# A change to a kernel

A Trainium2 kernel in raw Bass. Each change is traced through the code before it is run; then its result is given, and at the end why.

## The inputs

From the reference program:

~~~python
kernel_name = 'mk_perceiver_d2_seqx_r4_09e98b'
~~~

The reference program's inputs, by name, type and shape:

~~~text
x: float32 [8, 64, 256]
ctx_1024: float32 [8, 1024, 256]
fside_Bx16xSxS2_0: float32 [8, 16, 64, 1024]
L0_xattn_Wq: float32 [256, 256]
L0_xattn_Wk: float32 [256, 256]
L0_xattn_Wv: float32 [256, 256]
L0_xattn_Wo: float32 [256, 256]
L0_xattn_W1: float32 [1024, 256]
L0_xattn_b1: float32 [1024]
L0_xattn_W2: float32 [256, 1024]
L0_xattn_b2: float32 [256]
L0_xattn_g1: float32 [256]
L0_xattn_be1: float32 [256]
L0_xattn_g2: float32 [256]
L0_xattn_be2: float32 [256]
L0_attn_Ww: float32 [256, 256]
L0_attn_Wr: float32 [256, 256]
L0_attn_decay: float32 [4]
L0_attn_log_alpha: float32 [4]
L0_ffn_Wg: float32 [8, 256, 1024]
L0_ffn_Wu: float32 [8, 256, 1024]
L0_ffn_Wd: float32 [8, 1024, 256]
L1_xattn_Wq: float32 [256, 1024]
L1_xattn_Wkv: float32 [256, 2048]
L1_xattn_Wout: float32 [1024, 256]
L1_xattn_bout: float32 [256]
L1_attn_W_qkv: float32 [768, 256]
L1_attn_W_proj: float32 [256, 256]
L1_attn_b_proj: float32 [256]
L1_attn_ln_gamma: float32 [256]
L1_attn_ln_beta: float32 [256]
L1_attn_spatial_centers: float32 [256, 2]
L1_ffn_Wr: float32 [8, 256]
L1_ffn_br: float32 [8]
L1_ffn_W1: float32 [8, 1024, 256]
L1_ffn_b1: float32 [8, 1024]
L1_ffn_W2: float32 [8, 256, 1024]
L1_ffn_b2: float32 [8, 256]
~~~

## The kernel

This version passes the check below. Parts that the changes do not touch are left out, as marked.

~~~python
import numpy as np
import concourse.bass as bass
from concourse import mybir
from concourse.alu_op_type import AluOpType as ALU
F32 = mybir.dt.float32
F32R = mybir.dt.float32r
ACT = mybir.ActivationFunctionType
AX = mybir.AxisListType
P = 128
B, S, D = 8, 64, 256
TOK = B * S
NT = TOK // P
KC = D // P
KEYS = 1024
KT = KEYS // P
H, DK = 16, 16
FF, FC = 1024, 8
NEXP = 8
MH, MD = 4, 64
LEVELS = 6
XH, XD = 16, 64
GRP, GI = 8, 8
GM = KEYS // S
EPS = 1e-5
BIG = 1e30
def const_layout():
    p = np.arange(P)[:, None]
    c = np.arange(P)[None, :]
    c8 = np.arange(8)[None, :]
    i, j = c, p
    same = (i // S) == (j // S)
    parts = {
        "ident": (p == c),
        "head8": (p // DK == c8),
        "pair32": (p // 64 == np.arange(32)[None, :] // DK),
        "pick64": (p % 64 == np.arange(64)[None, :]),
        "half2": ((p % 32) // DK == np.arange(2)[None, :]),
        "group": np.where(p % GI == c % GI, 0.0, -BIG),
        "upper": same & (i > j),
        "dist": np.where(same & (i > j), i - j, 0),
        "low0": same & (p % 2 == 1) & (c == p - 1),
        "first": np.broadcast_to(8.0 - c8, (P, 8)),
        "rowsel": np.concatenate([np.broadcast_to(p == e, (P, P)) for e in range(NEXP)], 1),
    }
    for k in range(LEVELS):
        s = 2 ** k
        parts[f"up{k}"] = (i // (2 * s) == j // (2 * s)) & (i // s % 2 == 1) & (j // s % 2 == 0)
    at, where, cols = 0, {}, []
    for name, a in parts.items():
        a = np.asarray(a, np.float32)
        where[name] = (at, at + a.shape[1])
        at += a.shape[1]
        cols.append(a)
    return where, np.concatenate(cols, 1)
CONST_AT, CONST = const_layout()
NVEC = 8
V_B2, V_G2, V_BE2, V_BOUT, V_BPROJ, V_LNG, V_LNB, V_RBR = range(NVEC)
class Chain:
    def __init__(self, eng, sem):
        self.eng, self.sem, self.base, self.n = eng, sem, 0, 0
    def add(self, ins):
        self.n += 1
        return ins.then_inc(self.sem, 1)
    def sync(self):
        self.eng.wait_ge(self.sem, self.base + self.n)
    def step(self, ins):
        self.add(ins)
        self.sync()
    def enter(self, i, per):
        self.before, self.per = self.base + self.n, per
        self.base, self.n = i * per + self.before, 0
    def leave(self, times):
        assert self.n == self.per, self.n
        self.base, self.n = self.before + times * self.per, 0
def perceiver(nc, A, out):
    sems = {}
    def sem(name):
        if name not in sems:
            sems[name] = nc.alloc_semaphore(name)
        return sems[name]
    def sb(name, *shape):
        return nc.alloc_sbuf_tensor(name, [P, *shape], F32)
# ... lines 83 to 88 left out
    aT = sb("aT", KC, TOK)
# ... lines 90 to 93 left out
    xnT_h = nc.alloc_sbuf_tensor("xnT_h", [P, KC, TOK], F32R)
    xnT_l = nc.alloc_sbuf_tensor("xnT_l", [P, KC, TOK], F32R)
    arena_base = nc.sbuf_base
    arena = sb("arena", 36000)
    PS = nc.alloc_psum_tensor("PS", [P, 8, 512], F32)
    def C(name):
        a, b = CONST_AT[name]
        return consts[:, a:b]
    class Carve:
        def __init__(self, at=0):
            self.at = at
        def __call__(self, *shape):
            n = int(np.prod(shape))
            v = arena[:, self.at:self.at + n]
            self.at += n
            assert self.at <= 36000, self.at
            if len(shape) == 1:
                return v
            names = "abcd"[:len(shape)]
            return v.rearrange(f"p ({' '.join(names)}) -> p {' '.join(names)}",
                               **{k: s for k, s in zip(names[1:], shape[1:])})
    def carve_r(carve, name, *shape):
        t = nc.alloc_sbuf_tensor_at(name, [P, *shape], F32R, offset=arena_base + 4 * carve.at)
        carve.at += int(np.prod(shape))
        assert carve.at <= 36000, carve.at
        return t
    def wide(ap):
        return ap.bitcast(F32)
    def bank(n, k=1):
        return PS[:, n:n + k, :].rearrange("p a b -> p (a b)")
    def bcast(ap, axis, shape):
        return ap.unsqueeze(axis).to_broadcast([ap.shape[0], *shape])
    def settle(eng, name):
        eng.sem_inc(sem(f"waited_{name}"), 1)
    stats = small[:, 0:24].rearrange("p (t s) -> p t s", t=NT)
    mv = small[:, 24:32].rearrange("p (t s) -> p t s", t=NT)
# ... lines 130 to 136 left out
    pT = ca(4, KT, P)
    rsum0, nmax0, rinv0 = ca(8), ca(8), ca(4)
    ca.at = after_w
    ring = ca(8, KEYS)
    ctxT0 = hT[:].rearrange("p a b -> p (a b)")[:, 0:KC * KEYS].rearrange("p (k n) -> p k n", k=KC)
    v0 = hT[:].rearrange("p a b -> p (a b)")[:, KC * KEYS:].rearrange("p (k n) -> p k n", k=KT)
    ctx_h, ctx_l = carve_r(ca, "ctx_h", KC, KEYS), carve_r(ca, "ctx_l", KC, KEYS)
    kT_h, kT_l = carve_r(ca, "kT_h", KC, KEYS), carve_r(ca, "kT_l", KC, KEYS)
    qz_h, qz_l = carve_r(ca, "qz_h", KC, 8, S), carve_r(ca, "qz_l", KC, 8, S)
    q_h, q_l = carve_r(ca, "q_h", KC, TOK), carve_r(ca, "q_l", KC, TOK)
    wk_h, wk_l = carve_r(ca, "wk_h", KC, D), carve_r(ca, "wk_l", KC, D)
# ... lines 148 to 150 left out
    rdiag = ca(4, 32)
    osel, osel2 = ca(S), ca(S)
# ... lines 153 to 155 left out
    MT, IT, T, TT, CT, X = (cb(MH, NT, P) for _ in range(6))
# ... lines 157 to 160 left out
    CW = 6 * P
# ... lines 162 to 168 left out
    U = cd(KC, XH, TOK)
# ... lines 170 to 210 left out
    def ln_act(act, k):
        act.wait_ge(sem("ln_var"), k)
        act.activation(std, var_eps, ACT.Sqrt).then_inc(sem("ln_std"), 1)
    def tr_pe(pe, k, src, b0=0):
        pe.wait_ge(sem("tr_src"), k)
        for kc in range(KC):
            for t in range(NT):
                last = pe.transpose(PS[:, b0 + kc, t * P:(t + 1) * P],
                                    src[:, t, kc * P:(kc + 1) * P], C("ident"))
            last.then_inc(sem("tr_ps"), 1)
    def tr_dve(dve, k, dst, b0=0, affine=None):
        dve.wait_ge(sem("tr_ps"), 2 * k - 1)
        if affine:
            dve.tensor_scalar(dst[:, 0], bank(b0), cols[:, 0:1], cols[:, 2:3], ALU.mult,
                              ALU.add).then_inc(sem("tr_sb"), 1)
        else:
            dve.tensor_copy(dst[:, 0], bank(b0)).then_inc(sem("tr_sb"), 1)
    def tr_act(act, k, dst, b0=0, affine=None):
        act.wait_ge(sem("tr_ps"), 2 * k)
        if affine:
            act.activation(dst[:, 1], bank(b0 + 1), ACT.Identity, scale=cols[:, 1:2],
                           bias=cols[:, 3:4]).then_inc(sem("tr_sb"), 1)
        else:
            act.copy(dst[:, 1], bank(b0 + 1)).then_inc(sem("tr_sb"), 1)
    def split_act(act, k, b0=0):
        act.wait_ge(sem("tr_ps"), 2 * k)
        for kc in range(KC):
            act.copy(xnT_h[:, kc], bank(b0 + kc)).then_inc(sem("tr_h"), 1)
    def split_dve(dve, n, b0=0):
        for kc in range(KC):
            dve.wait_ge(sem("tr_h"), 2 * n + kc - 1)
            dve.tensor_tensor(xnT_l[:, kc], bank(b0 + kc), wide(xnT_h[:, kc]), ALU.subtract)\
               .then_inc(sem("tr_l"), 1)
    def mm3(pe, out, a, b, start=True, stop=True):
        pe.matmul(out, a[0], b[0], start=start, stop=False)
        pe.matmul(out, a[0], b[1], start=False, stop=False)
        return pe.matmul(out, a[1], b[0], start=False, stop=stop)
    def tok_mm(pe, lhsT, rhs, b0, s, n=D):
        kk = lhsT.shape[1]
        for t in range(NT):
            for k in range(kk):
                last = pe.matmul(PS[:, b0 + t // 2, (t % 2) * D:(t % 2) * D + n],
                                 lhsT[:, k, t * P:(t + 1) * P], rhs[:, k, 0:n],
                                 start=k == 0, stop=k == kk - 1)
            if t % 2:
                last.then_inc(s, 1)
    def two(ap, i):
        return ap[:, 2 * i:2 * i + 2, :].rearrange("p a b -> p (a b)")
    def vec(i):
        return bcast(vecs[:, i, :], 1, (2, D))
    def pair(ap, i):
        return ap[:, 2 * i:2 * i + 2, :]
    def bankpair(b):
        return PS[:, b, :].rearrange("p (a b) -> p a b", a=2)
    with nc.Block() as block:
        @block.sync
        def _(sp):
            sp.dma_start(x_tok[:], A["x"].rearrange("(t p) d -> p t d", p=P)).then_inc(sem("in_x"), 16)
            sp.dma_start(consts[:], A["consts"]).then_inc(sem("in_const"), 16)
            def w_in(dst, src, s):
                sp.dma_start(dst, src.rearrange("(k p) n -> p k n", p=P)).then_inc(sem(s), 16)
# ... lines 272 to 274 left out
            with sp.Fori(0, B) as b:
                sp.wait_ge(sem("a_cl"), b * 2 + 1)
                settle(sp, "sp")
                sp.dma_start(ctxT0, A["ctxT"][bass.ds(b, 1)].rearrange("a (k p) n -> p (a k) n", p=P))\
                  .then_inc(sem("a_ctx_in"), 16)
                for u in range(8):
                    sp.wait_ge(sem("a_tps"), b * 16 + 2 * u + 3)
                    settle(sp, "sp")
                    sp.dma_start(ring[:, u, :],
                                 A["bias"][bass.ds(b, 1), 2 * u:2 * u + 2].rearrange("a h q k -> (a h q) k"))\
                      .then_inc(sem(f"a_bias_in{u}"), 16)
            sp.wait_ge(sem("a_ot"), 2 * B + 1)
            w_in(wo0, A["wo0"], "in_wo0")
            w_in(w1_0, A["w1_0"], "in_w12")
# ... lines 289 to 333 left out
        def _(pe):
            pe.sem_inc(sem("a_tps"), 16)
            for e2 in range(2):
                pe.sem_inc(sem(f"f_wfree{e2}"), 1)
            pe.sem_inc(sem("d_sim"), 1)
            pe.sem_inc(sem("d_w"), 1)
            pe.sem_inc(sem("c_dn"), 4)
            pe.sem_inc(sem("f_dn"), 4)
            pe.wait_ge(sem("in_const"), 16)
            tr_pe(pe, 1, xn_tok)
            pe.wait_ge(sem("in_wq0"), 16)
            pe.wait_ge(sem("tr_sb"), 2)
            for mo in range(KC):
                for ki in range(KC):
                    last = pe.matmul(bank(2 + mo), wq0[:, ki, mo * P:(mo + 1) * P], xnT[:, ki],
                                     start=ki == 0, stop=ki == KC - 1)
                last.then_inc(sem("a_qps"), 1)
            def keys(b):
                pe.wait_ge(sem("a_cl"), b * 2 + 3)
                for n in range(4):
                    mo, half = n // 2, n % 2
                    if n < 2:
                        pe.wait_ge(sem(f"a_tev{n}"), (b - 1) * 8 + 7)
                    else:
                        pe.wait_ge(sem("a_kl"), b * 4 + n - 1)
                    for ki in range(KC):
                        w, c = slice(mo * P, (mo + 1) * P), slice(half * 512, (half + 1) * 512)
                        last = mm3(pe, bank(4 + half), (wk_h[:, ki, w], wk_l[:, ki, w]),
                                   (ctx_h[:, ki, c], ctx_l[:, ki, c]), ki == 0, ki == KC - 1)
                    last.then_inc(sem("a_kps"), 1)
            def batch(b, last_batch=False):
                def scores(u):
                    if u % 4 == 0:
                        pe.wait_ge(sem("a_kl"), b * 4 + (2 if u < 4 else 4))
                    pe.wait_ge(sem("a_z"), b * 8 + u + 1)
                    kc, j = u // 4, u % 4
                    q = [t[:, kc, 2 * j:2 * j + 2, :].rearrange("p a b -> p (a b)") for t in (qz_h, qz_l)]
                    for half in range(2):
                        c = slice(half * 512, (half + 1) * 512)
                        last = mm3(pe, bank(2 * (u % 2) + half), q, (kT_h[:, kc, c], kT_l[:, kc, c]))
                    last.then_inc(sem("a_s"), 1)
                def transposes(u):
                    pe.wait_ge(sem("a_exp"), b * 8 + u + 1)
                    for g in range(2):
                        if u == 0:
                            pe.wait_ge(sem("a_vev"), b * 4 + 3 + g)
                        elif u == 6 and not last_batch:
                            pe.wait_ge(sem("a_kl"), b * 4 + 7 + g)
                        else:
                            pe.wait_ge(sem(f"a_tev{g}"), b * 8 + u + 1)
                        for c in range(4):
                            last = pe.transpose(PS[:, 4 + g, c * P:(c + 1) * P],
                                                ring[:, u, (4 * g + c) * P:(4 * g + c + 1) * P], C("ident"))
                        last.then_inc(sem("a_tps"), 1)
                def weighted(kc):
                    for g in range(2):
                        pe.wait_ge(sem(f"a_tev{g}"), b * 8 + 4 * kc + 5)
                    pe.wait_ge(sem("a_ot"), b * 2 + kc + 1)
                    for kt in range(KT):
                        for j in range(4):
                            pe.matmul(PS[32 * j:32 * j + 32, 6, 0:P],
                                      v0[:, kt, kc * P + 32 * j:kc * P + 32 * j + 32],
                                      pT[:, j, kt, :], start=kt == 0, stop=kt == KT - 1)
                    pe.wait_ge(sem("a_rl"), b * 2 + kc + 1)
                    for j in range(4):
                        last = pe.matmul(PS[32 * j:32 * j + 32, 7, 0:S], rdiag[:, j, :], C("pick64"),
                                         start=True, stop=True)
                    last.then_inc(sem("a_pv"), 1)
                pe.wait_ge(sem("a_qz"), b + 1)
                scores(0)
                scores(1)
                pe.wait_ge(sem("a_kl"), b * 4 + 4)
                for n in range(4):
                    if n < 2:
                        pe.wait_ge(sem(f"a_tev{n}"), b * 8 + 1)
                    else:
                        pe.wait_ge(sem("a_vev"), b * 4 + n - 1)
                    for kt in (2 * n, 2 * n + 1):
                        for ki in range(KC):
                            c = slice(kt * P, (kt + 1) * P)
                            last = mm3(pe, PS[:, 4 + n % 2, (kt % 2) * D:(kt % 2 + 1) * D],
                                       (ctx_h[:, ki, c], ctx_l[:, ki, c]), (wv_h[:, ki], wv_l[:, ki]),
                                       ki == 0, ki == KC - 1)
                    last.then_inc(sem("a_vps"), 1)
                for u in range(2, 8):
                    scores(u)
                    transposes(u - 2)
                    if u == 5:
                        weighted(0)
                if not last_batch:
                    keys(b + 1)
                transposes(6)
                transposes(7)
                weighted(1)
            pe.wait_ge(sem("a_wkv"), 2)
            pe.wait_ge(sem("a_cl"), 3)
            for n in range(4):
                if n >= 2:
                    pe.wait_ge(sem("a_kl"), n - 1)
                for ki in range(KC):
                    w, c = slice((n // 2) * P, (n // 2 + 1) * P), slice((n % 2) * 512, (n % 2 + 1) * 512)
                    last = mm3(pe, bank(4 + n % 2), (wk_h[:, ki, w], wk_l[:, ki, w]),
                               (ctx_h[:, ki, c], ctx_l[:, ki, c]), ki == 0, ki == KC - 1)
                last.then_inc(sem("a_kps"), 1)
            with pe.Fori(0, B - 1) as b:
                batch(b)
            batch(B - 1, last_batch=True)
            pe.wait_ge(sem("in_wo0"), 16)
            pe.wait_ge(sem("a_ot"), 2 * B + 1)
            tok_mm(pe, aT, wo0, 0, sem("a2_o"))
            tr_pe(pe, 2, tmp_tok, 4)
            pe.wait_ge(sem("in_w12"), 32)
            pe.wait_ge(sem("tr_sb"), 4)
            for c in range(FC):
# ... lines 448 to 461 left out
            for h in range(MH):
                r = slice(64 * (h % 2), 64 * (h % 2) + 64)
                for t in range(NT):
                    wk_t = wkT[r, h // 2, 2 * t:2 * t + 2, :].rearrange("p a b -> p (a b)")
# ... lines 466 to 513 left out
                def down(s):
                    pe.wait_ge(sem("c_hl"), i * 16 + s + 1)
                    for t in range(NT):
                        tk = slice(t * P, (t + 1) * P)
                        last = mm3(pe, PS[:, 4 + t, 0:D], (h_h[:, s % 4, tk], h_l[:, s % 4, tk]),
                                   (w_h[:, s % 4, 4 * P:], w_l[:, s % 4, 4 * P:]), False, False)
                    last.then_inc(sem("c_dn"), 1)
# ... lines 521 to 541 left out
            def q_mm(c):
                if c >= 2:
                    pe.wait_ge(sem("d_qa"), c - 1)
                    pe.wait_ge(sem("d_qd"), c - 1)
                for ki in range(KC):
                    last = pe.matmul(bank(c % 2), wq1[:, ki, c * P:(c + 1) * P], xnT[:, ki],
                                     start=ki == 0, stop=ki == KC - 1)
                last.then_inc(sem("d_q"), 1)
            q_mm(0)
            for c in range(FC):
# ... lines 552 to 555 left out
                for h2 in range(2):
                    for dc in range(KC):
                        if c:
                            pe.wait_ge(sem(f"d_ue{dc}"), 2 * (c - 1) + h2 + 1)
                        pe.matmul(bank(2 + 2 * h2 + dc), wkT1[:, c, dc * P:(dc + 1) * P],
                                  qz1[:, c % 2, h2, :], start=True, stop=True).then_inc(sem(f"d_u{dc}"), 1)
            with pe.Fori(0, B) as b:
                pe.wait_ge(sem("d_ctxT"), b * 16 + 16)
# ... lines 564 to 652 left out
            for e in range(NEXP):
# ... lines 654 to 656 left out
                pe.matmul(bank(e % 2), consts[0:NEXP, a + e * P:a + (e + 1) * P], ohT[0:NEXP],
                          start=True, stop=True).then_inc(sem("f_sel"), 1)
            pe.wait_ge(sem("f_ch"), NEXP)
            for t in range(NT):
                pe.matmul(PS[:, 4 + t, 0:D], ohT[0:NEXP, t * P:(t + 1) * P], b2f[0:NEXP],
                          start=True, stop=False)
            with pe.Fori(0, NEXP // 2) as i:
                def down(s):
                    pe.wait_ge(sem("f_hd"), i * 16 + s + 5)
                    for t in range(NT):
                        last = pe.matmul(PS[:, 4 + t, 0:D], hT[:, s % 4, t * P:(t + 1) * P],
                                         wf2[s // 8][:, s % 8, :], start=False, stop=False)
                    last.then_inc(sem("f_dn"), 1)
                    if s % 8 == 7:
                        pe.drain().then_inc(sem(f"f_wfree{s // 8}"), 1)
# ... lines 672 to 683 left out
                down(15)
            for t in range(NT):
                last = pe.matmul(PS[:, 4 + t, 0:D], zero8[0:NEXP], b2f[0:NEXP], start=False, stop=True)
            last.then_inc(sem("f_done"), 1)
        @block.scalar
        def _(act):
            act.sem_inc(sem("a_tev1"), 1)
            ln_act(act, 1)
            tr_act(act, 1, xnT)
            for mo in range(KC):
                act.wait_ge(sem("a_qps"), mo + 1)
                act.mul(qT0[:, mo], bank(2 + mo), DK ** -0.5).then_inc(sem("a_qsb"), 1)
            for mo in range(KC):
                act.wait_ge(sem("a_qsb"), mo + 1)
                act.copy(q_h[:, mo], qT0[:, mo]).then_inc(sem("a_qh"), 1)
            act.wait_ge(sem("in_wkv0"), 32)
            act.copy(wk_h[:], wk0).then_inc(sem("a_wkvh"), 1)
            act.copy(wv_h[:], wv0).then_inc(sem("a_wkvh"), 1)
            def context(b, ki):
                act.wait_ge(sem("a_ctx_in"), b * 16 + 16)
                act.copy(ctx_h[:, ki], ctxT0[:, ki]).then_inc(sem("a_ch"), 1)
            def keys(b):
                for n in range(4):
                    act.wait_ge(sem("a_kps"), b * 4 + n + 1)
                    act.copy(kT_h[:, n // 2, (n % 2) * 512:(n % 2 + 1) * 512], bank(4 + n % 2))\
                       .then_inc(sem("a_kh"), 1)
            def batch(b, last_batch=False):
                def exps(u):
                    act.wait_ge(sem("a_z"), b * 8 + u + 3)
                    act.activation(ring[:, u, :], ring[:, u, :], ACT.Exp, bias=nmax0[:, u:u + 1], scale=-1.0,
                                   accum_out=rsum0[:, u:u + 1]).then_inc(sem("a_exp"), 1)
                def evac(u):
                    act.wait_ge(sem("a_tps"), b * 16 + 2 * u + 18)
                    act.copy(pT[:, u % 4, 4:8, :].rearrange("p a b -> p (a b)"), bank(5))\
                       .then_inc(sem("a_tev1"), 1)
                exps(0)
                exps(1)
                for n in range(4):
                    act.wait_ge(sem("a_vps"), b * 4 + n + 1)
                    act.copy(v0[:, 2 * n:2 * n + 2, :].rearrange("p a b -> p (a b)"), bank(4 + n % 2))\
                       .then_inc(sem("a_vev"), 1)
                for u in range(2, 8):
                    exps(u)
                    evac(u - 2)
                    if not last_batch and u in (4, 5):
                        context(b + 1, u - 4)
                if not last_batch:
                    keys(b + 1)
                evac(6)
                evac(7)
            context(0, 0)
            context(0, 1)
            keys(0)
            with act.Fori(0, B - 1) as b:
                batch(b)
            batch(B - 1, last_batch=True)
            ln_act(act, 2)
            act.wait_ge(sem("in_vecs"), 32)
            tr_act(act, 2, xnT, 4, affine=True)
            for c in range(FC):
                act.wait_ge(sem("a2_h"), c + 1)
# ... lines 745 to 749 left out
            for i in range(2):
                act.wait_ge(sem("b_v"), i + 1)
                act.copy(two(vb, i), bank(2 + i)).then_inc(sem("b_vsb"), 1)
            act.wait_ge(sem("b_ss"), 1)
            act.activation(rinvB, ssq, ACT.Sqrt).then_inc(sem("b_norm"), 1)
# ... lines 755 to 768 left out
            for k in range(1, LEVELS):
                for h in range(MH):
                    act.wait_ge(sem("b_x"), 4 * (k - 1) + h + 1)
                    act.copy(X[:, h].rearrange("p a b -> p (a b)"), bank(h)).then_inc(sem("b_xsb"), 1)
            for i in range(2):
                act.wait_ge(sem("b_vn"), i + 1)
                act.copy(two(vnew, i), bank(4 + i)).then_inc(sem("b_vnsb"), 1)
            tr_act(act, 5, aT)
            ln_act(act, 5)
            def weights(i, s):
                if s % 8 == 0:
                    act.wait_ge(sem(f"c_w{s // 8 % 2}"), (i + s // 16) * 16 + 16)
                act.wait_ge(sem("c_dn"), i * 16 + s + 1)
                act.copy(w_h[:, s % 4, :], stage[s // 8 % 2][:, s % 8, :]).then_inc(sem("c_wh"), 1)
            def experts(i, last_two=False):
                for s in range(16):
                    act.wait_ge(sem("c_g"), i * 16 + s + 1)
                    act.activation(sg[:, s % 2, :], bank(s % 2), ACT.Silu).then_inc(sem("c_sg"), 1)
                    if not (last_two and s >= 14):
                        weights(i, s + 2)
                    act.wait_ge(sem("c_hd"), i * 16 + s + 3)
                    act.wait_ge(sem("c_dn"), i * 16 + s + 1)
                    act.copy(h_h[:, s % 4, :], hm[:, s % 2, :]).then_inc(sem("c_hh"), 1)
            weights(0, 0)
            weights(0, 1)
# ... lines 794 to 799 left out
            for c in range(FC):
# ... lines 801 to 807 left out
                for h2 in range(2):
                    act.wait_ge(sem("d_u1"), 2 * c + h2 + 1)
                    act.copy(U[:, 1, 2 * c + h2, :], bank(3 + 2 * h2)).then_inc(sem("d_ue1"), 1)
            with act.Fori(0, B) as b:
                for hf in range(2):
                    act.wait_ge(sem("d_z"), b * 2 + hf + 1)
                    act.activation(Z[:, hf], Z[:, hf], ACT.Exp).then_inc(sem("d_e"), 1)
                for hf in range(2):
                    act.wait_ge(sem("d_t"), b * 2 + hf + 1)
                    act.copy(PTx[:, hf].rearrange("p a b -> p (a b)"), bank(2 + hf)).then_inc(sem("d_te"), 1)
                for hf in range(2):
                    act.wait_ge(sem("d_w"), b * 4 + hf * 2 + 3)
# ... lines 820 to 822 left out
            for c in range(FC):
                act.wait_ge(sem("d_o"), c + 1)
                act.copy(hT[:, c, :], bank(c % 2)).then_inc(sem("d_oe"), 1)
            ln_act(act, 7)
            tr_act(act, 8, xnT)
            for mo in range(KC):
                act.wait_ge(sem("e_qk"), mo + 1)
                act.mul(qTe[:, mo, :], bank(2 + mo), DK ** -0.5).then_inc(sem("e_qsb"), 1)
            for i in range(2):
                act.wait_ge(sem("e_v"), i + 1)
                act.copy(two(ve, i), bank(6 + i)).then_inc(sem("e_qsb"), 1)
            for n in range(2 * NT):
                act.wait_ge(sem("e_z"), n + 1)
                v = Ze[:, n // 2, 8 * (n % 2):8 * (n % 2) + 8, :]
                act.activation(v, v, ACT.Exp).then_inc(sem("e_e"), 1)
            for n in range(4 * NT):
                act.wait_ge(sem("e_t"), n + 1)
                act.copy(PzT[:, n // 4 % 2, 4 * (n % 4):4 * (n % 4) + 4, :].rearrange("p a b -> p (a b)"),
                         bank(n % 4)).then_inc(sem("e_te"), 1)
            tr_act(act, 9, aT)
            ln_act(act, 8)
            ln_act(act, 9)
            tr_act(act, 10, xnT)
            act.wait_ge(sem("f_oht"), 1)
            act.copy(ohT[0:NEXP], PS[0:NEXP, 3, :]).then_inc(sem("f_ohs"), 1)
            for e in range(NEXP):
                act.wait_ge(sem("f_sel"), e + 1)
                act.copy(chosen[:, e, :], bank(e % 2)).then_inc(sem("f_ch"), 1)
            with act.Fori(0, NEXP // 2) as i:
                for s in range(16):
                    if s % 8 == 0:
# ... lines 854 to 856 left out
                    act.activation(rel[:, s % 2, :], bank(s % 4), ACT.Relu, bias=bf1[s // 8][:, s % 8:s % 8 + 1])\
                       .then_inc(sem("f_rel"), 1)
        @block.vector
        def _(dve):
            ch = Chain(dve, sem("dve_own"))
            dve.sem_inc(sem("a_z"), 2)
            dve.sem_inc(sem("a_tev0"), 1)
            dve.sem_inc(sem("a_ot"), 1)
            dve.sem_inc(sem("c_hd"), 2)
            dve.sem_inc(sem("a_cl"), 1)
            dve.sem_inc(sem("c_wl"), 16)
            dve.sem_inc(sem("f_hd"), 4)
            dve.memset(zero8, 0.0).then_inc(sem("c_zero"), 1)
            dve.wait_ge(sem("in_x"), 16)
            ln_dve(dve, ch, 1, x_tok, xn_tok).then_inc(sem("tr_src"), 1)
            tr_dve(dve, 1, xnT)
            def context(b, ki):
                dve.wait_ge(sem("a_ch"), b * 2 + ki + 1)
                dve.tensor_tensor(ctx_l[:, ki], ctxT0[:, ki], wide(ctx_h[:, ki]), ALU.subtract)\
                   .then_inc(sem("a_cl"), 1)
            def keys(b):
                for n in range(4):
                    c = slice((n % 2) * 512, (n % 2 + 1) * 512)
                    dve.wait_ge(sem("a_kh"), b * 4 + n + 1)
                    dve.tensor_tensor(kT_l[:, n // 2, c], bank(4 + n % 2), wide(kT_h[:, n // 2, c]), ALU.subtract)\
                       .then_inc(sem("a_kl"), 1)
            def queries(b, ch):
                n = 0
                for part, z in ((q_h, qz_h), (q_l, qz_l)):
                    for kc in range(KC):
                        last = dve.tensor_tensor(z[:, kc], bcast(wide(part[:, kc, bass.ds(b * S, S)]), 1, (8, S)),
                                                 bcast(C("head8"), 2, (8, S)), ALU.mult)
                        n += 1
                        if n < 4:
                            ch.add(last)
                last.then_inc(sem("a_qz"), 1)
            def batch(b, last_batch=False):
                def scores(u):
                    dve.wait_ge(sem("a_s"), b * 8 + u + 1)
                    dve.wait_ge(sem(f"a_bias_in{u}"), b * 16 + 16)
                    if not last_batch:
                        settle(dve, "dve")
                    dve.tensor_tensor_reduce(out=ring[:, u, :], in0=bank(2 * (u % 2), 2), in1=ring[:, u, :],
                                             scale=-1.0, scalar=3e38, op0=ALU.add, op1=ALU.min,
                                             accum_out=nmax0[:, u:u + 1]).then_inc(sem("a_z"), 1)
                def evac(u):
                    dve.wait_ge(sem("a_tps"), b * 16 + 2 * u + 17)
                    dve.tensor_copy(pT[:, u % 4, 0:4, :].rearrange("p a b -> p (a b)"), bank(4))\
                       .then_inc(sem("a_tev0"), 1)
                def inverse(kc):
                    dve.wait_ge(sem("a_exp"), b * 8 + 4 * kc + 4)
                    ch.step(dve.reciprocal(rinv0, rsum0[:, 4 * kc:4 * kc + 4]))
                    dve.tensor_tensor(rdiag, bcast(rinv0, 2, (4, 32)), bcast(C("pair32"), 1, (4, 32)),
                                      ALU.mult).then_inc(sem("a_rl"), 1)
                def outputs(kc):
                    dve.wait_ge(sem("a_pv"), b * 2 + kc + 1)
                    ch.step(dve.tensor_scalar(osel, PS[:, 6, 0:S], C("half2")[:, 0:1], None, ALU.mult))
                    ch.step(dve.scalar_tensor_tensor(osel2, PS[:, 6, S:2 * S], C("half2")[:, 1:2], osel,
                                                     ALU.mult, ALU.add))
                    dve.tensor_tensor(aT[:, kc, bass.ds(b * S, S)], osel2, PS[:, 7, 0:S], ALU.mult)\
                       .then_inc(sem("a_ot"), 1)
                scores(0)
                scores(1)
                for u in range(2, 8):
                    scores(u)
                    evac(u - 2)
                    if not last_batch and u in (4, 5):
                        context(b + 1, u - 4)
                    if u == 5:
                        inverse(0)
                    if u == 6:
                        outputs(0)
                if not last_batch:
                    queries(b + 1, ch)
                    keys(b + 1)
                evac(6)
                evac(7)
                inverse(1)
                outputs(1)
            for mo in range(KC):
                dve.wait_ge(sem("a_qh"), mo + 1)
                ch.add(dve.tensor_tensor(q_l[:, mo], qT0[:, mo], wide(q_h[:, mo]), ALU.subtract))
            dve.wait_ge(sem("a_wkvh"), 2)
            dve.tensor_tensor(wk_l[:], wk0, wide(wk_h[:]), ALU.subtract).then_inc(sem("a_wkv"), 1)
            dve.tensor_tensor(wv_l[:], wv0, wide(wv_h[:]), ALU.subtract).then_inc(sem("a_wkv"), 1)
            context(0, 0)
            context(0, 1)
            ch.sync()
            dve.wait_ge(sem("in_const"), 16)
            queries(0, ch)
            keys(0)
            with dve.Fori(0, B - 1) as b:
                ch.enter(b, 9)
                batch(b)
                ch.leave(B - 1)
            batch(B - 1, last_batch=True)
            for i in range(2):
                dve.wait_ge(sem("a2_o"), i + 1)
                ch.add(dve.tensor_tensor(two(y_tok, i), bank(i), two(xn_tok, i), ALU.add))
            ch.sync()
            ln_dve(dve, ch, 2, y_tok, tmp_tok).then_inc(sem("tr_src"), 1)
            dve.wait_ge(sem("in_vecs"), 32)
            tr_dve(dve, 2, xnT, 4, affine=True)
            for i in range(2):
                dve.wait_ge(sem("a2_y"), i + 1)
# ... lines 962 to 967 left out
            for i in range(2):
                ch.add(dve.tensor_tensor(pair(y_tok, i), pair(y_tok, i), vec(V_G2), ALU.mult))
            ch.sync()
            for i in range(2):
# ... lines 972 to 1001 left out
            for h in range(MH):
# ... lines 1003 to 1010 left out
                ch.step(dve.tensor_tensor(TT[:, h], tiles(C("ident")), TT[:, h], ALU.subtract))
                dve.tensor_tensor(CT[:, h], MT[:, h], tiles(C("up1")), ALU.mult).then_inc(sem("b_ct"), 1)
            for k in range(1, LEVELS):
                for h in range(MH):
# ... lines 1015 to 1017 left out
                    if k == LEVELS - 1:
                        dve.tensor_tensor(TT[:, h], TT[:, h], new_tt, ALU.subtract).then_inc(sem("b_inv"), 1)
                        continue
                    ch.add(dve.tensor_tensor(TT[:, h], TT[:, h], new_tt, ALU.subtract))
# ... lines 1022 to 1041 left out
            def weights(i, s):
                dve.wait_ge(sem("c_wh"), i * 16 + s + 1)
                dve.tensor_tensor(w_l[:, s % 4, :], stage[s // 8 % 2][:, s % 8, :], wide(w_h[:, s % 4, :]),
                                  ALU.subtract).then_inc(sem("c_wl"), 1)
            def experts(i, last_two=False):
                for s in range(16):
                    dve.wait_ge(sem("c_sg"), i * 16 + s + 1)
                    dve.wait_ge(sem("c_u"), i * 16 + s + 1)
                    dve.tensor_tensor(hm[:, s % 2, :], bank(2 + s % 2), sg[:, s % 2, :], ALU.mult)\
                       .then_inc(sem("c_hd"), 1)
                    if not (last_two and s >= 14):
                        weights(i, s + 2)
                    dve.wait_ge(sem("c_hh"), i * 16 + s + 1)
                    dve.tensor_tensor(h_l[:, s % 4, :], hm[:, s % 2, :], wide(h_h[:, s % 4, :]), ALU.subtract)\
                       .then_inc(sem("c_hl"), 1)
# ... lines 1057 to 1119 left out
            for kc in range(KC):
                dve.wait_ge(sem("e_qk"), 3 + kc)
                dve.tensor_tensor(kTz[:, kc], bcast(bank(4 + kc), 1, (8, TOK)), bcast(C("head8"), 2, (8, TOK)),
                                  ALU.mult).then_inc(sem("e_ksb"), 1)
            ch.step(dve.memset(Pz[:], 0.0))
            for n in range(2 * NT):
# ... lines 1126 to 1166 left out
            ch.step(dve.tensor_tensor(eq8, eq8, bcast(C("first"), 1, (NT, NEXP)), ALU.mult))
            ch.step(dve.reduce_max(top, eq8, axis=AX.X))
            dve.tensor_tensor(oh8, eq8, bcast(top, 2, (NT, NEXP)), ALU.is_equal).then_inc(sem("f_oh"), 1)
            dve.wait_ge(sem("f_ch"), NEXP)
            with dve.Fori(0, NEXP // 2) as i:
# ... lines 1172 to 1182 left out
def kernel(**inputs):
# ... lines 1184 to 1216 left out
    for k, v in arrays.items():
        v = np.ascontiguousarray(v)
        sent[f"in_{k}"] = v
        A[k] = nc.dram_tensor(f"in_{k}", v.shape, mybir.dt.from_np(v.dtype), kind="ExternalInput").ap()
    out = nc.dram_tensor("out", (TOK, D), F32, kind="ExternalOutput").ap()
# ... lines 1222 to 1225 left out
~~~

## The check

Each version is built for the chip and then run in the instruction-level simulator with its race detector on. The run must end, and the outputs must be finite and agree with the reference within bounds. A version can fail by a data race, a semaphore race, a deadlock, NaN or inf, wrong values, a read of memory that it has not written, or a refusal by the build. The simulator fills memory that was never written with NaN and refuses most reads of bytes that still belong to an earlier tile.

## Change 1, to the kernel above

~~~diff
--- before.py
+++ after.py
@@ -55,6 +55,10 @@
 CONST_AT, CONST = const_layout()
 NVEC = 8
 V_B2, V_G2, V_BE2, V_BOUT, V_BPROJ, V_LNG, V_LNB, V_RBR = range(NVEC)
+TILES = [("V", n) for n in range(4)] + [("T", u, g) for u in range(6) for g in range(2)]
+TILES += [("K", n) for n in range(4)] + [("T", u, g) for u in (6, 7) for g in range(2)]
+def tile_bank(*tile):
+    return 4 + TILES.index(tile) % 3
 class Chain:
     def __init__(self, eng, sem):
         self.eng, self.sem, self.base, self.n = eng, sem, 0, 0
@@ -348,23 +352,43 @@
                     last = pe.matmul(bank(2 + mo), wq0[:, ki, mo * P:(mo + 1) * P], xnT[:, ki],
                                      start=ki == 0, stop=ki == KC - 1)
                 last.then_inc(sem("a_qps"), 1)
-            def keys(b):
+            def tile_free(b, *tile):
+                at = TILES.index(tile)
+                old, ob = TILES[at - 3], b if at >= 3 else b - 1
+                if old[0] == "V":
+                    pe.wait_ge(sem("a_vev"), ob * 4 + old[1] + 1)
+                elif old[0] == "K":
+                    pe.wait_ge(sem("a_kl"), (ob + 1) * 4 + old[1] + 1)
+                else:
+                    pe.wait_ge(sem(f"a_tev{old[2]}"), ob * 8 + old[1] + 3)
+            def keys(b, free=lambda n: None):
                 pe.wait_ge(sem("a_cl"), b * 2 + 3)
                 for n in range(4):
-                    mo, half = n // 2, n % 2
-                    if n < 2:
-                        pe.wait_ge(sem(f"a_tev{n}"), (b - 1) * 8 + 7)
-                    else:
-                        pe.wait_ge(sem("a_kl"), b * 4 + n - 1)
+                    free(n)
                     for ki in range(KC):
-                        w, c = slice(mo * P, (mo + 1) * P), slice(half * 512, (half + 1) * 512)
-                        last = mm3(pe, bank(4 + half), (wk_h[:, ki, w], wk_l[:, ki, w]),
+                        w, c = slice((n // 2) * P, (n // 2 + 1) * P), slice((n % 2) * 512, (n % 2 + 1) * 512)
+                        last = mm3(pe, bank(tile_bank("K", n)), (wk_h[:, ki, w], wk_l[:, ki, w]),
                                    (ctx_h[:, ki, c], ctx_l[:, ki, c]), ki == 0, ki == KC - 1)
                     last.then_inc(sem("a_kps"), 1)
-            def batch(b, last_batch=False):
+            def weighted(b, kc):
+                for g in range(2):
+                    pe.wait_ge(sem(f"a_tev{g}"), b * 8 + 4 * kc + 6)
+                pe.wait_ge(sem("a_ot"), b * 2 + kc + 1)
+                for kt in range(KT):
+                    for j in range(4):
+                        pe.matmul(PS[32 * j:32 * j + 32, 7, 0:P],
+                                  v0[:, kt, kc * P + 32 * j:kc * P + 32 * j + 32],
+                                  pT[:, j, kt, :], start=kt == 0, stop=kt == KT - 1)
+                pe.wait_ge(sem("a_rl"), b * 2 + kc + 1)
+                for j in range(4):
+                    last = pe.matmul(PS[32 * j:32 * j + 32, 7, P:P + S], rdiag[:, j, :], C("pick64"),
+                                     start=True, stop=True)
+                last.then_inc(sem("a_pv"), 1)
+            def batch(b, first=False, last_batch=False):
                 def scores(u):
                     if u % 4 == 0:
                         pe.wait_ge(sem("a_kl"), b * 4 + (2 if u < 4 else 4))
+                        pe.wait_ge(sem("a_qz"), b * 4 + (2 if u < 4 else 4))
                     pe.wait_ge(sem("a_z"), b * 8 + u + 1)
                     kc, j = u // 4, u % 4
                     q = [t[:, kc, 2 * j:2 * j + 2, :].rearrange("p a b -> p (a b)") for t in (qz_h, qz_l)]
@@ -375,43 +399,27 @@
                 def transposes(u):
                     pe.wait_ge(sem("a_exp"), b * 8 + u + 1)
                     for g in range(2):
-                        if u == 0:
-                            pe.wait_ge(sem("a_vev"), b * 4 + 3 + g)
-                        elif u == 6 and not last_batch:
-                            pe.wait_ge(sem("a_kl"), b * 4 + 7 + g)
+                        if u == 6 and last_batch:
+                            pe.wait_ge(sem(f"a_tev{g}"), b * 8 + 8)
                         else:
-                            pe.wait_ge(sem(f"a_tev{g}"), b * 8 + u + 1)
+                            tile_free(b, "T", u, g)
+                        n = tile_bank("T", u, g)
                         for c in range(4):
-                            last = pe.transpose(PS[:, 4 + g, c * P:(c + 1) * P],
+                            last = pe.transpose(PS[:, n, c * P:(c + 1) * P],
                                                 ring[:, u, (4 * g + c) * P:(4 * g + c + 1) * P], C("ident"))
                         last.then_inc(sem("a_tps"), 1)
-                def weighted(kc):
-                    for g in range(2):
-                        pe.wait_ge(sem(f"a_tev{g}"), b * 8 + 4 * kc + 5)
-                    pe.wait_ge(sem("a_ot"), b * 2 + kc + 1)
-                    for kt in range(KT):
-                        for j in range(4):
-                            pe.matmul(PS[32 * j:32 * j + 32, 6, 0:P],
-                                      v0[:, kt, kc * P + 32 * j:kc * P + 32 * j + 32],
-                                      pT[:, j, kt, :], start=kt == 0, stop=kt == KT - 1)
-                    pe.wait_ge(sem("a_rl"), b * 2 + kc + 1)
-                    for j in range(4):
-                        last = pe.matmul(PS[32 * j:32 * j + 32, 7, 0:S], rdiag[:, j, :], C("pick64"),
-                                         start=True, stop=True)
-                    last.then_inc(sem("a_pv"), 1)
-                pe.wait_ge(sem("a_qz"), b + 1)
                 scores(0)
                 scores(1)
+                if not first:
+                    weighted(b - 1, 1)
                 pe.wait_ge(sem("a_kl"), b * 4 + 4)
                 for n in range(4):
-                    if n < 2:
-                        pe.wait_ge(sem(f"a_tev{n}"), b * 8 + 1)
-                    else:
-                        pe.wait_ge(sem("a_vev"), b * 4 + n - 1)
+                    if not (first and n < 3):
+                        tile_free(b, "V", n)
                     for kt in (2 * n, 2 * n + 1):
                         for ki in range(KC):
                             c = slice(kt * P, (kt + 1) * P)
-                            last = mm3(pe, PS[:, 4 + n % 2, (kt % 2) * D:(kt % 2 + 1) * D],
+                            last = mm3(pe, PS[:, tile_bank("V", n), (kt % 2) * D:(kt % 2 + 1) * D],
                                        (ctx_h[:, ki, c], ctx_l[:, ki, c]), (wv_h[:, ki], wv_l[:, ki]),
                                        ki == 0, ki == KC - 1)
                     last.then_inc(sem("a_vps"), 1)
@@ -419,25 +427,21 @@
                     scores(u)
                     transposes(u - 2)
                     if u == 5:
-                        weighted(0)
+                        weighted(b, 0)
                 if not last_batch:
-                    keys(b + 1)
+                    keys(b + 1, lambda n: tile_free(b, "K", n))
                 transposes(6)
                 transposes(7)
-                weighted(1)
             pe.wait_ge(sem("a_wkv"), 2)
-            pe.wait_ge(sem("a_cl"), 3)
-            for n in range(4):
-                if n >= 2:
-                    pe.wait_ge(sem("a_kl"), n - 1)
-                for ki in range(KC):
-                    w, c = slice((n // 2) * P, (n // 2 + 1) * P), slice((n % 2) * 512, (n % 2 + 1) * 512)
-                    last = mm3(pe, bank(4 + n % 2), (wk_h[:, ki, w], wk_l[:, ki, w]),
-                               (ctx_h[:, ki, c], ctx_l[:, ki, c]), ki == 0, ki == KC - 1)
-                last.then_inc(sem("a_kps"), 1)
-            with pe.Fori(0, B - 1) as b:
+            def first_free(n):
+                if n == 3:
+                    pe.wait_ge(sem("a_kl"), 1)
+            keys(0, first_free)
+            batch(0, first=True)
+            with pe.Fori(1, B - 1) as b:
                 batch(b)
             batch(B - 1, last_batch=True)
+            weighted(B - 1, 1)
             pe.wait_ge(sem("in_wo0"), 16)
             pe.wait_ge(sem("a_ot"), 2 * B + 1)
             tok_mm(pe, aT, wo0, 0, sem("a2_o"))
@@ -687,7 +691,7 @@
             last.then_inc(sem("f_done"), 1)
         @block.scalar
         def _(act):
-            act.sem_inc(sem("a_tev1"), 1)
+            act.sem_inc(sem("a_tev1"), 2)
             ln_act(act, 1)
             tr_act(act, 1, xnT)
             for mo in range(KC):
@@ -705,7 +709,7 @@
             def keys(b):
                 for n in range(4):
                     act.wait_ge(sem("a_kps"), b * 4 + n + 1)
-                    act.copy(kT_h[:, n // 2, (n % 2) * 512:(n % 2 + 1) * 512], bank(4 + n % 2))\
+                    act.copy(kT_h[:, n // 2, (n % 2) * 512:(n % 2 + 1) * 512], bank(tile_bank("K", n)))\
                        .then_inc(sem("a_kh"), 1)
             def batch(b, last_batch=False):
                 def exps(u):
@@ -714,17 +718,17 @@
                                    accum_out=rsum0[:, u:u + 1]).then_inc(sem("a_exp"), 1)
                 def evac(u):
                     act.wait_ge(sem("a_tps"), b * 16 + 2 * u + 18)
-                    act.copy(pT[:, u % 4, 4:8, :].rearrange("p a b -> p (a b)"), bank(5))\
+                    act.copy(pT[:, u % 4, 4:8, :].rearrange("p a b -> p (a b)"), bank(tile_bank("T", u, 1)))\
                        .then_inc(sem("a_tev1"), 1)
                 exps(0)
                 exps(1)
                 for n in range(4):
                     act.wait_ge(sem("a_vps"), b * 4 + n + 1)
-                    act.copy(v0[:, 2 * n:2 * n + 2, :].rearrange("p a b -> p (a b)"), bank(4 + n % 2))\
+                    act.copy(v0[:, 2 * n:2 * n + 2, :].rearrange("p a b -> p (a b)"), bank(tile_bank("V", n)))\
                        .then_inc(sem("a_vev"), 1)
                 for u in range(2, 8):
+                    evac(u - 2)
                     exps(u)
-                    evac(u - 2)
                     if not last_batch and u in (4, 5):
                         context(b + 1, u - 4)
                 if not last_batch:
@@ -734,7 +738,8 @@
             context(0, 0)
             context(0, 1)
             keys(0)
-            with act.Fori(0, B - 1) as b:
+            batch(0)
+            with act.Fori(1, B - 1) as b:
                 batch(b)
             batch(B - 1, last_batch=True)
             ln_act(act, 2)
@@ -860,7 +865,7 @@
         def _(dve):
             ch = Chain(dve, sem("dve_own"))
             dve.sem_inc(sem("a_z"), 2)
-            dve.sem_inc(sem("a_tev0"), 1)
+            dve.sem_inc(sem("a_tev0"), 2)
             dve.sem_inc(sem("a_ot"), 1)
             dve.sem_inc(sem("c_hd"), 2)
             dve.sem_inc(sem("a_cl"), 1)
@@ -874,23 +879,30 @@
                 dve.wait_ge(sem("a_ch"), b * 2 + ki + 1)
                 dve.tensor_tensor(ctx_l[:, ki], ctxT0[:, ki], wide(ctx_h[:, ki]), ALU.subtract)\
                    .then_inc(sem("a_cl"), 1)
-            def keys(b):
+            def keys(b, also=lambda n: None):
                 for n in range(4):
                     c = slice((n % 2) * 512, (n % 2 + 1) * 512)
                     dve.wait_ge(sem("a_kh"), b * 4 + n + 1)
-                    dve.tensor_tensor(kT_l[:, n // 2, c], bank(4 + n % 2), wide(kT_h[:, n // 2, c]), ALU.subtract)\
-                       .then_inc(sem("a_kl"), 1)
-            def queries(b, ch):
-                n = 0
-                for part, z in ((q_h, qz_h), (q_l, qz_l)):
-                    for kc in range(KC):
-                        last = dve.tensor_tensor(z[:, kc], bcast(wide(part[:, kc, bass.ds(b * S, S)]), 1, (8, S)),
-                                                 bcast(C("head8"), 2, (8, S)), ALU.mult)
-                        n += 1
-                        if n < 4:
-                            ch.add(last)
-                last.then_inc(sem("a_qz"), 1)
-            def batch(b, last_batch=False):
+                    dve.tensor_tensor(kT_l[:, n // 2, c], bank(tile_bank("K", n)), wide(kT_h[:, n // 2, c]),
+                                      ALU.subtract).then_inc(sem("a_kl"), 1)
+                    also(n)
+            def queries(b, n):
+                part, z = ((q_h, qz_h), (q_l, qz_l))[n % 2]
+                dve.tensor_tensor(z[:, n // 2], bcast(wide(part[:, n // 2, bass.ds(b * S, S)]), 1, (8, S)),
+                                  bcast(C("head8"), 2, (8, S)), ALU.mult).then_inc(sem("a_qz"), 1)
+            def inverse(b, kc):
+                dve.wait_ge(sem("a_exp"), b * 8 + 4 * kc + 4)
+                ch.step(dve.reciprocal(rinv0, rsum0[:, 4 * kc:4 * kc + 4]))
+                dve.tensor_tensor(rdiag, bcast(rinv0, 2, (4, 32)), bcast(C("pair32"), 1, (4, 32)),
+                                  ALU.mult).then_inc(sem("a_rl"), 1)
+            def outputs(b, kc):
+                dve.wait_ge(sem("a_pv"), b * 2 + kc + 1)
+                ch.step(dve.tensor_scalar(osel, PS[:, 7, 0:S], C("half2")[:, 0:1], None, ALU.mult))
+                ch.step(dve.scalar_tensor_tensor(osel2, PS[:, 7, S:2 * S], C("half2")[:, 1:2], osel,
+                                                 ALU.mult, ALU.add))
+                dve.tensor_tensor(aT[:, kc, bass.ds(b * S, S)], osel2, PS[:, 7, P:P + S], ALU.mult)\
+                   .then_inc(sem("a_ot"), 1)
+            def batch(b, first=False, last_batch=False):
                 def scores(u):
                     dve.wait_ge(sem("a_s"), b * 8 + u + 1)
                     dve.wait_ge(sem(f"a_bias_in{u}"), b * 16 + 16)
@@ -901,38 +913,26 @@
                                              accum_out=nmax0[:, u:u + 1]).then_inc(sem("a_z"), 1)
                 def evac(u):
                     dve.wait_ge(sem("a_tps"), b * 16 + 2 * u + 17)
-                    dve.tensor_copy(pT[:, u % 4, 0:4, :].rearrange("p a b -> p (a b)"), bank(4))\
+                    dve.tensor_copy(pT[:, u % 4, 0:4, :].rearrange("p a b -> p (a b)"), bank(tile_bank("T", u, 0)))\
                        .then_inc(sem("a_tev0"), 1)
-                def inverse(kc):
-                    dve.wait_ge(sem("a_exp"), b * 8 + 4 * kc + 4)
-                    ch.step(dve.reciprocal(rinv0, rsum0[:, 4 * kc:4 * kc + 4]))
-                    dve.tensor_tensor(rdiag, bcast(rinv0, 2, (4, 32)), bcast(C("pair32"), 1, (4, 32)),
-                                      ALU.mult).then_inc(sem("a_rl"), 1)
-                def outputs(kc):
-                    dve.wait_ge(sem("a_pv"), b * 2 + kc + 1)
-                    ch.step(dve.tensor_scalar(osel, PS[:, 6, 0:S], C("half2")[:, 0:1], None, ALU.mult))
-                    ch.step(dve.scalar_tensor_tensor(osel2, PS[:, 6, S:2 * S], C("half2")[:, 1:2], osel,
-                                                     ALU.mult, ALU.add))
-                    dve.tensor_tensor(aT[:, kc, bass.ds(b * S, S)], osel2, PS[:, 7, 0:S], ALU.mult)\
-                       .then_inc(sem("a_ot"), 1)
                 scores(0)
                 scores(1)
+                if not first:
+                    inverse(b - 1, 1)
+                    outputs(b - 1, 1)
                 for u in range(2, 8):
                     scores(u)
                     evac(u - 2)
                     if not last_batch and u in (4, 5):
                         context(b + 1, u - 4)
                     if u == 5:
-                        inverse(0)
+                        inverse(b, 0)
                     if u == 6:
-                        outputs(0)
+                        outputs(b, 0)
                 if not last_batch:
-                    queries(b + 1, ch)
-                    keys(b + 1)
+                    keys(b + 1, lambda n: queries(b + 1, n))
                 evac(6)
                 evac(7)
-                inverse(1)
-                outputs(1)
             for mo in range(KC):
                 dve.wait_ge(sem("a_qh"), mo + 1)
                 ch.add(dve.tensor_tensor(q_l[:, mo], qT0[:, mo], wide(q_h[:, mo]), ALU.subtract))
@@ -943,13 +943,15 @@
             context(0, 1)
             ch.sync()
             dve.wait_ge(sem("in_const"), 16)
-            queries(0, ch)
-            keys(0)
-            with dve.Fori(0, B - 1) as b:
-                ch.enter(b, 9)
+            keys(0, lambda n: queries(0, n))
+            batch(0, first=True)
+            with dve.Fori(1, B - 1) as b:
+                ch.enter(b - 1, 6)
                 batch(b)
-                ch.leave(B - 1)
+                ch.leave(B - 2)
             batch(B - 1, last_batch=True)
+            inverse(B - 1, 1)
+            outputs(B - 1, 1)
             for i in range(2):
                 dve.wait_ge(sem("a2_o"), i + 1)
                 ch.add(dve.tensor_tensor(two(y_tok, i), bank(i), two(xn_tok, i), ALU.add))
~~~

### Trace

1. Hunks in order.
- `TILES` and `tile_bank`: 24 tile names rotate over banks 4, 5 and 6.
- PE: `tile_free` is new; `keys` takes a `free` callback; `weighted` moves out of `batch` and uses only bank 7; `scores` waits on `a_qz` in fours.
- PE `transposes`: the waits become `tile_free`, except for u == 6 in the last batch.
- PE: `weighted(b - 1, 1)` now runs after `scores(1)` of the next batch; batch 0 is peeled and the Fori runs over 1..B-2.
- ACT: `a_tev1` starts at 2, banks come from `tile_bank`, evac precedes exps, batch 0 is peeled.
- DVE: `a_tev0` starts at 2, queries are interleaved with keys, `inverse` and `outputs` are delayed, and the Chain has 6 per trip.

2. Tile numbering.
- V0..V3 are 0..3, T(0,0)..T(5,1) are 4..15, K0..K3 are 16..19, T(6,0), T(6,1), T(7,0), T(7,1) are 20..23.
- The list has 24 entries and 24 % 3 = 0, so the rotation is unbroken between ordinary batches.
- Banks: V = 4,5,6,4; K = 5,6,4,5; T(6,0)=6, T(6,1)=4, T(7,0)=5, T(7,1)=6.

3. Is the evac arithmetic right? `a_tev0` and `a_tev1` start at 2 and gain 8 per batch, so after evac(u) the value is 8b+u+3. `tile_free` waits for `ob * 8 + old[1] + 3`, which matches.
- For b = 1, V0 looks at `TILES[-3]` = T(6,1) with ob = 0: tev1 >= 9 = 2+7. V1 needs T(7,0): tev0 >= 10. V2 needs T(7,1): tev1 >= 10.
- For b = 3, T(1,1) needs T(0,0): tev0 >= 27 = 2+24+1.
- These close on the increments in `evac`.

4. Are the K waits right in an ordinary batch?
- K0 needs T(4,1): tev1 >= 8b+7. K1 and K2 need T(5,0) and T(5,1): 8b+8. K3 needs K0: `a_kl` >= 4(b+1)+1.
- T(6,0), T(6,1) and T(7,0) need K1, K2 and K3: `a_kl` >= 4(b+1)+2, +3, +4. `keys(b + 1)` on DVE supplies exactly four, so batches 0..6 are served.

5. First batch. `keys(0, first_free)` writes banks 5, 6, 4, then 5 again after `a_kl` >= 1. V0..V2 have no tile wait, but `pe.wait_ge(sem("a_kl"), b * 4 + 4)` precedes them, so all K banks have been read. V3 waits for `a_vev` >= 1. Closed.

6. Last batch, b = 7. `keys(b + 1)` is skipped, so K0..K3 do not exist.
- T(6,g) takes the special branch: tev_g >= 64. evac(5) gives 56+5+3 = 64, and T(5,0) in bank 6 and T(5,1) in bank 4 are the right previous occupants. Closed.
- What does u = 7 do? The condition is `if u == 6 and last_batch`, so u = 7 goes to `tile_free(b, "T", 7, 0)`. Here at = 22 and old = `TILES[19]` = ("K", 3), so ob = 7.
- The wait is `pe.wait_ge(sem("a_kl"), (ob + 1) * 4 + old[1] + 1)` = 8*4+3+1 = 36.

7. How high can `a_kl` go? Its printed increments are only in DVE `keys`, four per call. The calls are keys(0) and keys(b+1) for b = 0..6: eight calls, 32 increments.
- Could a preset fill it? The `sem_inc` lists at the starts of PE, ACT and DVE name `a_tps`, `a_tev1`, `a_z`, `a_tev0`, `a_ot`, `a_cl` and others, never `a_kl`. A preset of 4 would also empty the wait `a_kl` >= 4 that guards the first V tiles, and both versions use zero-based counts.
- Could DVE add more later? After its last scores, DVE reaches evac(7), which waits for `a_tps` >= 7*16+14+17 = 143. The preset is 16, seven batches give 112, and T(0,0)..T(6,1) give 14: 142. The 143rd comes from T(7,0) itself, which PE has not issued.
- ACT evac(7) waits for 144 and stops too. SP waits for `a_ot` >= 17, which needs outputs(7,1) behind evac(7). PE, ACT, DVE and SP all stop, whatever the left-out lines of kernel and ln_dve do beyond this point.

8. Is there an earlier stop? In batch b, PE issues scores(0), scores(1), then weighted(b-1,1), which needs tev >= 8(b-1)+10 (evac(7), already done), `a_ot` >= 2b and `a_rl` >= 2b.
- DVE does scores(0), scores(1), then inverse(b-1,1), which waits for `a_exp` of an old batch, then outputs, which waits for `a_pv`. No cycle.
- ACT evac(u-2) before exps(u) needs transposes(u-2), which needs only exps(u-2) and earlier evacs. For u = 5, weighted(b,0) needs inverse(b,0), hence exps(3), done by then. No cycle.

9. Is there an earlier data race?
- `pT` slot 0 is rewritten by evac(0) of the next batch after transposes(0), which follows weighted(b-1,1) on PE. The Trainium skill, on TensorE, says matmuls start and complete in program order. `v0` is covered by `a_vps` behind the same matmuls.
- `rsum0[4:8]` is rewritten by exps(4), which needs `a_z` from DVE scores(4), after inverse(b-1,1).
- `rdiag` is rewritten after the `a_pv` wait of the previous outputs.
- `qz` is rewritten after `a_kh`, which follows `a_kps`, which follows scores(7).
- Bank 7 is rewritten only after the `a_ot` wait, so PE and DVE do not meet there. The second `start=True` clears bits of a group that has finished, and columns P:P+S are disjoint from 0:P. All closed.

10. Counts. `a_qz` gains 4 per batch and its waits are 4b+2 and 4b+4, in the order h and l of kc 0, then kc 1. The Chain has 1+2 twice, 6 per trip, over B-2 = 6 trips starting from `b - 1` = 0. Both agree, so the builder's assert holds.

11. Weighing. No race, stale read or bad operand was found before the tail of batch 7. The one fault is certain on every schedule: T(7,0) of the last batch inherits a wait for K3 of a ninth batch, 36 against a maximum of 32. The forecast is that the run stops there with PE waiting on `a_kl` and the other engines waiting behind it.

Verdict before the run: it deadlocks (chance of passing: 2 in 100).

### Result

The version deadlocked.

~~~text
DeadlockException: Deadlock detected!
simulate(): machine quiescent with 36 timeline(s) still parked — deadlock:
  core 0 I-1252: parked on SemWait { wait: SyncWait { sync_type: semaphore, id: 148, ant_name: Some("a_kl"), wait_mode: sem_ge_imm, wait_value: Some(36), wait_reg: None }, receive_overhead_ns: 29 }
  core 0 I-166: parked on SemWait { wait: SyncWait { sync_type: semaphore, id: 116, ant_name: Some("a_ot"), wait_mode: sem_ge_imm, wait_value: Some(17), wait_reg: None }, receive_overhead_ns: 0 }
  core 0 I-3222: parked on SemWait { wait: SyncWait { sync_type: semaphore, id: 107, ant_name: Some("a_tps"), wait_mode: sem_ge_imm, wait_value: Some(144), wait_reg: None }, receive_overhead_ns: 8 }
[cut]
~~~

## Trying a fix

Step 6 found this: I-1252 waits for `a_kl` at 36, batch 7's T(7,0) behind absent K3, against step 7's 32. `a_tps` 144 and `a_ot` 17 follow; the rest is cut. Bank 5 last held T(4,1), so T(7,0) needs `a_tev1` at `b * 8 + 7`; T(7,1) is already right.

~~~diff
--- before.py
+++ after.py
@@ -402,4 +402,6 @@
                         if u == 6 and last_batch:
                             pe.wait_ge(sem(f"a_tev{g}"), b * 8 + 8)
+                        elif u == 7 and g == 0 and last_batch:
+                            pe.wait_ge(sem("a_tev1"), b * 8 + 7)
                         else:
                             tile_free(b, "T", u, g)
~~~

In batch 7 the new wait is for 63, the value after ACT evac(4), and T(6,1) has already waited for 64. T(7,0) then issues; T(7,1) waits for `a_tev0` at 65 from evac(6), which needs only T(6,0). The last evacs bring both counts to 66 for `weighted(B - 1, 1)`. No count or bank changes. The remaining risk is a race or wrong value hidden in the tail, which looks small. Chance of passing: 90 in 100.

The patched version passed the check.

The run ended with outputs within bounds, so batch 7 no longer stops; the patched version was not run on a chip. The patch cures the fault and gives up no overlap: the wait for 63 names the true last reader of bank 5 and is already implied by T(6,1)'s wait for 64, so it adds no order. The rule for skipped tiles could instead sit in `tile_free`, beside the other predecessor rules.

## Why change 1 failed

The deciding rule is code arithmetic: a wait for at least a count needs that many increments. A wait for a slot's last reader must therefore name a tile that the run really produces, in this batch or an earlier one, unless a preset fills its count. Before the change, the `not last_batch` test kept u == 6 off `a_kl`, and u == 7 always waited on `a_tev`. A chip would hang as well; the Trainium skill's page on debugging hangs lists unsatisfiable waits as a usual cause.

The trace in hindsight. Steps 6 and 7 decided it, and the messages bear out both.

Two wordings in step 8 are false. The first says of weighted(b-1,1)'s wait "(evac(7), already done)". PE's scores(0) and scores(1) need only `a_z` up to 8b+2 and the `a_kl` and `a_qz` counts, all of which can be met before evac(7). So evac(7) may still be pending, and PE then waits for 8(b-1)+10. The finding of no cycle stands, since the `a_tps` increments that evac(7) needs come from transposes that PE has already issued.

The second says that transposes(u-2) "needs only exps(u-2) and earlier evacs". T(0,0), T(0,1) and T(1,0) follow V1, V2 and V3 in their banks, so they wait for `a_vev`. ACT makes those V copies before its first evac of the batch, so this wait closes no cycle either.

The patched version's pass supports step 9's absence of a race for the simulator only. The `a_kl` total rests on printed increments; the message fits it.

To carry over. When waits are derived from a rotating list of tiles, work out every entry's predecessor in the peeled last trip where some tiles are skipped, and compare each wait value with the total increments. With three banks, four skipped tiles touch T(7,0) as well as the u == 6 pair.
